# A change to a kernel

A Trainium2 kernel in raw Bass. Each change is traced through the code before it is run; then its result is given, and at the end why.

## The inputs

From the reference program:

~~~python
kernel_name = 'mk_gnn_resnorm_d4_gnn_r8_9682b7'
~~~

The reference program's inputs, by name, type and shape:

~~~text
x: float32 [12500, 128]
src: int32 [200000]
dst: int32 [200000]
L0_gnn_Wl1: float32 [128, 128]
L0_gnn_bl1: float32 [128]
L0_gnn_Wr1: float32 [128, 128]
L0_gnn_br1: float32 [128]
L0_gnn_att1: float32 [128]
L0_gnn_bias1: float32 [128]
L0_gnn_Wl2: float32 [128, 128]
L0_gnn_bl2: float32 [128]
L0_gnn_Wr2: float32 [128, 128]
L0_gnn_br2: float32 [128]
L0_gnn_att2: float32 [128]
L0_gnn_bias2: float32 [128]
L1_gnn_w_weight: float32 [128, 128]
L1_gnn_w_bias: float32 [128]
L1_gnn_a_weight: float32 [256]
L1_gnn_a_bias: float32 [1]
L1_gnn_trans_weight: float32 [128, 256]
L1_gnn_trans_bias: float32 [128]
L1_gnn_ln_gamma: float32 [128]
L1_gnn_ln_beta: float32 [128]
L2_gnn_W1: float32 [1, 256]
L2_gnn_b1: float32 [1]
L2_gnn_W2: float32 [128, 128]
L2_gnn_b2: float32 [128]
L2_gnn_w_ih: float32 [384, 128]
L2_gnn_w_hh: float32 [384, 128]
L2_gnn_b_ih: float32 [384]
L2_gnn_b_hh: float32 [384]
L3_gnn_W_src: float32 [128, 128]
L3_gnn_W_dst: float32 [128, 128]
L3_gnn_attn: float32 [8, 16]
L3_gnn_W_out: float32 [128, 128]
L3_gnn_b_out: float32 [128]
L3_gnn_gamma: float32 [128]
L3_gnn_beta: float32 [128]
~~~

## The kernel

This version passes the check below. Parts that the changes do not touch are left out, as marked.

~~~python
from contextlib import ExitStack
import concourse.bass as bass
from concourse import mybir
F32 = mybir.dt.float32
BF16 = mybir.dt.bfloat16
I32 = mybir.dt.int32
ALU = mybir.AluOpType
ACT = mybir.ActivationFunctionType
AX = mybir.AxisListType
P = 128
NEG = -1.0e30
SLOPE = 0.2
LN_EPS = 1e-5
G = 16
U = 4
PEEL = 2 * U
CH = 4
NCH = G // CH
# ... lines 19 to 26 left out
class Turn:
# ... lines 28 to 31 left out
    def slot(self, lag=0, slots=U):
        return (self.n - lag) % slots
# ... lines 34 to 37 left out
        self.sem, self.each, self.base = sem, each, base
    def at(self, it, k=0, lag=0):
        if isinstance(it, int):
            it = Turn(it)
        value = self.base + self.each * (it.n - lag) + k + 1
        if it.j is None:
            return (self.sem, value) if it.n >= lag else None
        return self.sem, it.j * (self.each * it.per) + value
# ... lines 46 to 48 left out
    def sem(self, it, lag=0):
        n = it if isinstance(it, int) else it.n
        return self.sems[(n - lag) % len(self.sems)]
    def at(self, it, lag=0):
        if isinstance(it, int):
            it = Turn(it)
        value = self.base + self.gain * ((it.n - lag) // len(self.sems) + 1)
        if it.j is None:
            return (self.sem(it, lag), value) if it.n >= lag else None
        return self.sem(it, lag), it.j * (self.gain * it.per // len(self.sems)) + value
# ... lines 59 to 66 left out
        sem = self.sem(name)
# ... lines 68 to 79 left out
        self.sem, self.n = sem, 0
# ... lines 81 to 86 left out
class On:
# ... lines 88 to 92 left out
    def hold_ge(self, point):
        if point is not None:
            self.eng.wait_ge(*point)
            if not isinstance(point[1], int):
                self.eng.sem_inc(self.anchor, 1)
# ... lines 98 to 116 left out
def build(nc, a, out):
# ... lines 118 to 122 left out
    S = SC * P
    NG = S // G
# ... lines 125 to 145 left out
    with ExitStack() as ctx:
# ... lines 147 to 150 left out
        bank = [ctx.enter_context(nc.psum_tensor(f"bank{n}", [P, 512], F32)) for n in range(8)]
        zeros = sb("zeros", [P, 6 * XW])
        ident = sb("ident", [P, P])
# ... lines 154 to 174 left out
        masked = sb("masked", [P, 2, P])
        seg_fwd = sb("seg_fwd", [P, P])
        seg_max = sb("seg_max", [P, P])
        run_max = sb("run_max", [P, P])
# ... lines 179 to 181 left out
        rescale = sb("rescale", [P, 2, P])
        decay_m = sb("decay_m", [P, P])
# ... lines 184 to 187 left out
        later = sb("later", [1, P])
# ... lines 189 to 262 left out
        def tile_set(k):
# ... lines 264 to 266 left out
            return dict(si=f(P, P).bitcast(I32), d=f(2 * P, P), s=f(3 * P, P),
                        rel=f(4 * P, P), sq=f(5 * P, P), sqi=f(6 * P, P).bitcast(I32), lo=f(7 * P, P),
                        st=f(20 * P, W1), hl=f(8 * P, 3 * P // 2).bitcast(BF16),
                        qi=f(12 * P, P).bitcast(I32), q=f(13 * P, P), r=f(14 * P, P), rr=f(15 * P, P),
                        rri=f(16 * P, P).bitcast(I32), rlo=f(17 * P, P), sl=f(18 * P, 2 * P).bitcast(BF16))
        def sp_prep(e, D):
            w = On(e, anchor)
            e.dma_start(ident[:, :], a["c_ident"]).then_inc(consts_in, 16)
# ... lines 275 to 284 left out
            for c in range(SC):
# ... lines 286 to 301 left out
                e.dma_start(step_tab[c * P:(c + 1) * P, :], t["st"]).then_inc(step_saved.sem(c), 16)
# ... lines 303 to 343 left out
        def pe_prep(e, D):
            w = On(e, anchor)
            e.wait_ge(consts_in, 16 * 6)
            for c in range(SC):
                w.wait_ge(key_spread.at(c))
                w.wait_ge(key_copied.at(c, lag=8))
                e.matmul(bank[c % 8][:, 0:P], kcol[:, c * P:(c + 1) * P], ident[:, :], start=True, stop=True
# ... lines 351 to 353 left out
            for c in range(SC):
# ... lines 355 to 360 left out
                e.transpose(bank[c % 2][:, 0:P], t["rel"], ident[:, :])
                e.transpose(bank[c % 2][:, P:2 * P], t["s"], ident[:, :])
                e.transpose(bank[c % 2][:, 2 * P:3 * P], t["q"], ident[:, :]).then_inc(tile_turned.sem, 1)
                if c == COLS_AT - 1:
                    w.wait_ge(edges_made.at(c - 1))
                    w.wait_ge(cols_made.at(0))
                    e.transpose(bank[COLS_AT % 2][0:3 * SC, 0:P], col3[:, :], ident[:, :]).then_inc(cols_turned.sem, 1)
# ... lines 368 to 441 left out
        def dve_prep_tile(e, c):
# ... lines 443 to 453 left out
            own.did(e.memset(t["st"][:, 0:P + 1], NEG))
            w.wait_ge(own.so_far())
            own.did(e.tensor_tensor(t["st"][:, 1:P], t["d"][:, 1:P], t["d"][:, 0:P - 1], ALU.not_equal))
            own.did(e.tensor_scalar(t["st"][:, P + 1:2 * P + 1], t["d"], t["d"][:, 0:1], NEG, ALU.not_equal, ALU.mult))
            own.did(e.tensor_copy(t["st"][:, 2 * P + 1:2 * P + 2], t["rel"][:, 0:1]))
            own.did(e.tensor_scalar(t["st"][:, 2 * P + 2:3 * P + 2], t["d"], t["d"][:, P - 1:P], NEG, ALU.not_equal, ALU.mult))
            w.wait_ge(own.so_far())
            e.tensor_scalar(t["st"][:, 1:P], t["st"][:, 1:P], NEG, None, ALU.mult).then_inc(step_made.sem, 1)
# ... lines 462 to 507 left out
        class Edges:
            def __init__(self, src_rows, heads, vector, saved):
# ... lines 510 to 518 left out
                four = lambda name: counts.events(name, NCH, NG)
# ... lines 520 to 522 left out
                self.gat = [counts.landing(f"rows_in_chunk{c}_slot", U, CH, NG) for c in range(NCH)]
                self.dist, self.side, self.edist = four("distances"), each("side_sums"), four("edge_distances")
                self.onehot_t = four("onehot_by_node")
                self.wide = heads > 1
# ... lines 527 to 530 left out
                if self.wide:
                    self.scaled, self.scaled_ones, self.half = four("scaled_rows"), four("scaled_ones"), one("old_sums_scaled")
                    self.later = one("maxima_of_later_steps")
                    self.later_row, self.run_first = one("later_maxima_row"), one("maxima_up_to_step")
                self.onehot_e = four("onehot_by_edge") if self.wide else each("weighted_onehot")
                self.block, self.acc = four("block_sums"), each("sums_added")
                self.to_steps, self.lasts, self.carried = one("logits_to_steps"), one("lasts_to_row"), one("carry_to_steps")
                self.to_edges, self.to_nodes = one("maxima_to_edges"), one("factors_to_nodes")
# ... lines 539 to 541 left out
                self.cin, self.run, self.drop, self.shifted = one("carry_in"), one("running_maxima"), one("drop"), one("shifted")
                self.less, self.factors = one("decay_less_one"), one("decay_by_node")
                self.masked = one("masked")
                self.zeroing, self.zeroed = [], None
            def w_last(self, it, lag, c):
                return self.onehot_e.at(it, c if self.wide else c * CH + CH - 1, lag)
# ... lines 548 to 551 left out
        def offsets(e, engine, it, lag, at, unit):
            _, v = nc.values_load_multi_w_load_instructions(
                row_sb[0:1, it.slot(lag), at:at + G].bitcast(I32), engines=[engine], min_val=0, max_val=(NB - 1) * unit,
                skip_runtime_bounds_check_because="the blocks are clamped to NB - 1 where the table is made")
            return v
        def sp_edges(e, L):
            w = On(e, anchor)
            def turn(it):
                u, i = it.slot(), it.number()
                w.hold_ge(L.acc.at(it, G - 1, lag=U))
                w.hold_ge(L.tab.at(it, lag=U))
                e.dma_start(edge_sb[:, u, :], edge_tab[bass.ds(i, 1), :, :].rearrange("o p k -> (o p) k")).then_inc(L.tab.sem(it), 16)
                e.dma_start(oh_rows[0:3, u, :], onehot_tab[:, bass.ds(i * (G * P), G * P)]).then_inc(L.tab.sem(it), 16)
                e.dma_start(row_sb[0:1, u, 0:L.rw], L.row_tab[bass.ds(i, 1), :]).then_inc(L.tab.sem(it), 16)
                for hd in range(L.heads):
                    e.dma_start(step_sb[hd * G:(hd + 1) * G, u, 0:L.SW], step_tab[bass.ds(i * G, G), 0:L.SW]).then_inc(L.tab.sem(it), 16)
                if it.j is None:
                    for table, z0, z1 in L.zeroing[it.n::PEEL]:
                        e.dma_start(table[z0 * P:z1 * P, :].rearrange("(p b) f -> p (b f)", p=P), zeros[:, 0:(z1 - z0) * XW]
                                    ).then_inc(L.zeroed, 16)
            turns(e, NG, 0, turn)
        def pool_edges(e, L):
            w = On(e, anchor)
            w.wait_ge(L.opened.at(0))
            def turn(it):
                u = it.slot()
                w.hold_ge(L.tab.at(it))
                for c in range(NCH):
                    w.hold_ge(L.block.at(it, c, lag=U))
                    for g in range(c * CH, (c + 1) * CH):
                        w.hold_ge(L.side.at(it, g - LEAD) if g >= LEAD else L.side.at(it, g + G - LEAD, lag=1))
                        e.indirect_dma_start(rows[:, u, g, 0:L.width], None, L.src_rows,
                                             bass.IndirectOffsetOnAxis(ap=edge_sb[:, u, g:g + 1].bitcast(I32), axis=0)
                                             ).then_inc(L.gat[c].sem(it), 16)
            turns(e, NG, 0, turn)
        def pe_edges(e, L):
            w = On(e, anchor)
            w.wait_ge(L.opened.at(0))
            RW = L.RW
            lt, st, rt_ = bank[6][0:RW, 0:P], bank[6][:, P:P + RW], bank[6][:, P:P + RW]
            y1, y2 = bank[6][0:1, 2 * P:2 * P + RW], bank[6][0:RW, 3 * P:3 * P + 1]
            y0, y3 = bank[6][0:1, 0:RW], bank[6][0:RW, 3 * P + 1:3 * P + 2]
            def distances(it, c, lag):
                if c == 0:
                    w.hold_ge(L.tab.at(it, lag=lag))
                w.wait_ge(L.onehot_t.at(it, c - 1, lag) if c else L.onehot_t.at(it, NCH - 1, lag + 1))
                e.matmul(bank[0][:, :], oh_w[:, :], oh_rows[:, it.slot(lag), c * CH * P:(c + 1) * CH * P],
                         start=True, stop=True).then_inc(L.dist.sem, 1)
            def side(it, c, at):
                w.wait_ge(L.onehot_t.at(it, c))
                if L.vector:
                    w.wait_ge(L.gat[c].at(it))
                    w.wait_ge(L.larger.at(it, c - 2) if c >= 2 else L.larger.at(it, c + 2, lag=1))
                elif c == 0:
                    w.wait_ge(L.score.at(it, lag=1))
                for k in range(CH):
                    g = c * CH + k
                    oh = oh_node(c)[:, k * P:(k + 1) * P]
                    if L.vector:
                        o = bank[2 + c % 2][:, k * P:(k + 1) * P]
                        e.matmul(o, oh, dst_flat[:, bass.ds(at[g], P)], start=True, stop=False)
                        e.matmul(o, ident[:, :], rows[:, it.slot(), g, 0:P], start=False, stop=True).then_inc(L.side.sem, 1)
                    else:
                        e.matmul(bank[2][:, g:g + 1], oh, dst_flat[:, bass.ds(at[g], 1)], start=True, stop=True).then_inc(L.side.sem, 1)
            def block_sums(it, g):
                if L.wide:
                    if g % CH == 0:
                        w.wait_ge(L.onehot_e.at(it, g // CH, lag=2))
                        w.wait_ge(L.scaled.at(it, g // CH, lag=2))
                        w.wait_ge(L.scaled_ones.at(it, g // CH, lag=2))
                else:
                    w.wait_ge(L.onehot_e.at(it, g, lag=2))
                if g % 2 == 0:
                    w.wait_ge(L.acc.at(it, g - 5, lag=2) if g >= 6 else L.acc.at(it, same_bank_last(g), lag=3))
                r = (xw[:, (g // CH) % 2, (g % CH) * AW:(g % CH) * AW + AW] if L.wide else rows[:, it.slot(2), g, 0:XW])
                ins = e.matmul(sum_bank(g)[:, (g % 2) * AW:(g % 2) * AW + L.aw], oh_e[:, g % 8, :], r,
                               start=True, stop=True)
                if g % CH == CH - 1:
                    ins.then_inc(L.block.sem, 1)
            def edge_distances(it, c, lag):
                w.wait_ge(L.w_last(it, lag, c - 1) if c else L.w_last(it, lag + 1, NCH - 1))
                for k in range(CH):
                    g = c * CH + k
# ... lines 635 to 640 stand in the diff
                    w.hold_ge(L.tab.at(it))
                    at = offsets(e, mybir.EngineType.PE, it, 0, G, P)
                    if not L.vector:
                        distances(it, 0, 0)
                for c in range(NCH):
                    if not L.vector and now and c + 1 < NCH:
                        distances(it, c + 1, 0)
                    if now:
                        side(it, c, at)
                    if L.vector and c < 2 and now:
# ... lines 651 to 656 stand in the diff
                    if one and c == 0:
                        w.hold_ge(L.masked.at(it, lag=1))
                        if L.wide:
                            w.hold_ge(L.later.at(it, lag=2))
                        e.transpose(lt, masked[:, it.slot(1, 2), 0:RW], ident[:, :]).then_inc(L.to_steps.sem, 1)
                    if one and c == 1:
                        w.hold_ge(L.back.at(it, lag=1))
                        if L.wide:
                            e.transpose(y0, seg_max[0:RW, 0:1], ident[0:RW, 0:RW])
                        e.transpose(y1, seg_max[0:RW, P - 1:P], ident[0:RW, 0:RW]).then_inc(L.lasts.sem, 1)
                    if one and c == 2:
                        w.hold_ge(L.cin_row.at(it, lag=1))
                        ins = e.transpose(y2, cin_row[:, 0:RW], ident[0:1, 0:1])
                        if L.wide:
# ... lines 671 to 682 stand in the diff
                    elif two:
                        edge_distances(it, c + 1, 2)
            if L.vector:
                distances(Turn(0), 0, 0)
                distances(Turn(0), 1, 0)
            turns(e, NG, 2, turn, ahead=int(L.vector))
        def act_edges(e, L):
            w = On(e, anchor)
            w.wait_ge(L.opened.at(0))
            RW, heads, hw = L.RW, L.heads, L.hw
            def onehot_by_node(it, c, lag):
                w.wait_ge(L.dist.at(it, c, lag))
                w.wait_ge(L.side.at(it, c * CH + CH - 1, lag + 1))
                e.activation(oh_node(c), bank[0][:, :], ACT.Relu, bias=1.0, scale=-1.0).then_inc(L.onehot_t.sem, 1)
            def onehot_by_edge(it, c):
                w.wait_ge(L.edist.at(it, c, lag=2))
                if L.wide:
                    w.wait_ge(L.block.at(it, c - 2, lag=2) if c >= 2 else L.block.at(it, c + 2, lag=3))
                    s = c % 2 * CH
                    e.activation(oh_e[:, s:s + CH, :].rearrange("p s n -> p (s n)"), bank[7][:, :], ACT.Relu,
                                 bias=1.0, scale=-1.0).then_inc(L.onehot_e.sem, 1)
                    return
                if c == 0:
                    w.wait_ge(L.minus.at(it, lag=2))
                for g in range(c * CH, (c + 1) * CH):
                    w.wait_ge(L.block.at(it, c - 2, lag=2) if c >= 2 else L.block.at(it, c + 2, lag=3))
                    e.activation(oh_e[:, g % 8, :], bank[7][:, (g % CH) * P:(g % CH + 1) * P], ACT.Relu,
                                 bias=weight[:, it.slot(2, 2), g:g + 1], scale=minus_w[:, it.slot(2, 2), g:g + 1]
                                 ).then_inc(L.onehot_e.sem, 1)
            def scaled_ones(it, c):
                if c == 0:
                    w.wait_ge(L.exps.at(it, lag=2))
                w.wait_ge(L.block.at(it, c - 2, lag=2) if c >= 2 else L.block.at(it, c + 2, lag=3))
                e.copy(view(xw[:, c % 2, hw:], [(AW, CH), (hw + 1, heads)]),
                       view(weight[:, it.slot(2, 2), c * CH:(c + 1) * CH], [(1, CH), (G, heads)])).then_inc(L.scaled_ones.sem, 1)
            def turn(it):
                now, one, two = it.runs(0, NG), it.runs(1, NG), it.runs(2, NG)
                if now and not L.vector:
                    onehot_by_node(it, 0, 0)
                if two:
                    w.wait_ge(L.shifted.at(it, lag=2))
                    if L.wide:
                        w.wait_ge(L.scaled.at(it, NCH - 1, lag=3))
                        w.wait_ge(L.scaled_ones.at(it, NCH - 1, lag=3))
                    else:
                        w.wait_ge(L.onehot_e.at(it, G - 1, lag=3))
                    e.activation(weight[:, it.slot(2, 2), 0:RW], shifted[:, 0:RW], ACT.Exp).then_inc(L.exps.sem, 1)
                    w.wait_ge(L.exps.at(it, lag=2))
                    e.mul(minus_w[:, it.slot(2, 2), :], weight[:, it.slot(2, 2), 0:G], -1.0).then_inc(L.minus.sem, 1)
                    onehot_by_edge(it, 0)
                for c in range(NCH):
                    if two and L.wide:
                        scaled_ones(it, c)
                    if two and c:
                        onehot_by_edge(it, c)
                    if not L.vector and now and c + 1 < NCH:
                        onehot_by_node(it, c + 1, 0)
                    if now and L.vector:
                        w.wait_ge(L.side.at(it, c * CH + CH - 1))
                        w.wait_ge(L.summed.at(it, c - 2) if c >= 2 else L.summed.at(it, c + 2, lag=1))
                        e.mul(lrelu[:, c % 2, :], bank[2 + c % 2][:, :], SLOPE).then_inc(L.sloped.sem, 1)
                    if L.vector and c < 2 and now:
                        onehot_by_node(it, c + 2, 0)
                    if L.vector and c >= 2 and it.runs(-1, NG):
                        onehot_by_node(it, c - 2, -1)
                if one:
                    w.wait_ge(L.drop.at(it, lag=1))
                    e.activation(cin[0:RW, 2:3], cin[0:RW, 1:2], ACT.Exp).then_inc(L.decay.sem, 1)
            if L.vector:
                onehot_by_node(Turn(0), 0, 0)
                onehot_by_node(Turn(0), 1, 0)
            turns(e, NG, 2, turn, ahead=int(L.vector))
        def dve_edges(e, L):
            w = On(e, anchor)
            RW, heads, hw = L.RW, L.heads, L.hw
            hg = lambda x: x.rearrange("p (h g) -> p h g", h=heads)
            cv = lambda t, k: t[:, 0:heads * (G + 1)].rearrange("o (h k) -> o h k", h=heads)[:, :, k]
            lt, st, rt_ = bank[6][0:RW, 0:P], bank[6][:, P:P + RW], bank[6][:, P:P + RW]
            y1, y2 = bank[6][0:1, 2 * P:2 * P + RW], bank[6][0:RW, 3 * P:3 * P + 1]
            for point in L.saved:
                w.wait_ge(point)
            e.memset(rows[:, :, :, P:XW], 1.0)
            if L.wide:
# ... lines 766 to 787 left out
            def scaled_rows(it, c):
                if not (L.wide and it.runs(2, NG)):
# ... lines 790 to 793 left out
                e.tensor_tensor(view(xw[:, c % 2, :], [(AW, CH), (hw + 1, heads), (1, hw)]),
                                view(rows[:, it.slot(2), c * CH:(c + 1) * CH, :], [(XW, CH), (hw, heads), (1, hw)]),
                                view(weight[:, it.slot(2, 2), c * CH:(c + 1) * CH], [(1, CH), (G, heads), (0, hw)]),
                                ALU.mult).then_inc(L.scaled.sem, 1)
            def add_first(it, g, at):
                if not it.runs(2, NG) or L.wide and g:
# ... lines 800 to 804 left out
                if L.wide:
                    e.tensor_tensor(acc_tmp[:, g % 2, :].rearrange("p (h d) -> p h d", h=heads),
                                    old.rearrange("p (h d) -> p h d", h=heads),
                                    view(rescale[:, it.slot(2, 2), :], [(1, heads), (0, hw + 1)]), ALU.mult
# ... lines 809 to 811 left out
                e.scalar_tensor_tensor(old, old, rescale[:, it.slot(2, 2), g:g + 1], sum_bank(g)[:, (g % 2) * AW:(g % 2) * AW + L.aw],
                                       ALU.mult, ALU.add).then_inc(L.acc.sem, 1)
            def add_second(it, g, at):
                if not (L.wide and it.runs(2, NG)):
# ... lines 816 to 821 left out
            def turn(it):
                now, one, two = it.runs(0, NG), it.runs(1, NG), it.runs(2, NG)
                at = None
                s1 = it.slot(1)
# ... lines 826 to 828 left out
                if two:
                    w.hold_ge(L.tab.at(it, lag=2))
                    at = offsets(e, mybir.EngineType.DVE, it, 2, 0, AW)
                if two:
                    w.wait_ge(L.to_nodes.at(it, lag=2))
                    if L.wide:
                        e.tensor_scalar(rescale[:, it.slot(2, 2), 0:heads], view(st, [(G, heads)]), 1.0, None, ALU.add).then_inc(L.rescaled.sem, 1)
                    else:
                        e.tensor_scalar(rescale[:, it.slot(2, 2), 0:RW], st, 1.0, None, ALU.add).then_inc(L.rescaled.sem, 1)
                add_first(it, 0, at)
                if one:
                    w.wait_ge(L.to_steps.at(it, lag=1))
                    e.tensor_tensor_scan(seg_fwd[0:RW, :], step_sb[0:RW, s1, 0:P], lt, NEG, ALU.add, ALU.max).then_inc(L.fwd.sem, 1)
# ... lines 842 to 871 left out
                if one and L.wide:
                    w.wait_ge(L.lasts.at(it, lag=1))
                    e.tensor_tensor_scan(view(later[0:1, RW - 1:], [(-1, RW)]), view(row_sb[0:1, s1, L.FL0 + RW - 1:], [(-1, RW)]),
                                         view(bank[6][0:1, RW - 1:], [(-1, RW)]), NEG, ALU.add, ALU.max).then_inc(L.later.sem, 1)
# ... lines 876 to 883 left out
                if one and L.wide:
                    w.wait_ge(L.later.at(it, lag=1))
                    w.wait_ge(L.carried.at(it, lag=2))
                    e.tensor_tensor(hg(later_row[:, 0:RW])[:, :, 0:G - 1], hg(later[:, 0:RW])[:, :, 1:G],
# ... lines 888 to 894 left out
                if one:
                    w.wait_ge(L.carried.at(it, lag=1))
                    if L.wide:
# ... lines 898 to 901 left out
                if one:
                    w.wait_ge(L.cin.at(it, lag=1))
                    if L.wide:
                        e.scalar_tensor_tensor(seg_fwd[0:RW, :], step_sb[0:RW, s1, P + 1:2 * P + 1], cin[0:RW, 0:1],
                                               seg_max[0:RW, :], ALU.add, ALU.max).then_inc(L.run_first.sem, 1)
                    else:
                        e.scalar_tensor_tensor(run_max[0:RW, :], step_sb[0:RW, s1, P + 1:2 * P + 1], cin[0:RW, 0:1],
                                               seg_max[0:RW, :], ALU.add, ALU.max).then_inc(L.run.sem, 1)
                add_second(it, 9, at)
                if one and L.wide:
                    w.wait_ge(L.run_first.at(it, lag=1))
                    e.scalar_tensor_tensor(run_max[0:RW, :], step_sb[0:RW, s1, 2 * P + 2:3 * P + 2], cin[0:RW, 4:5],
                                           seg_fwd[0:RW, :], ALU.add, ALU.max).then_inc(L.run.sem, 1)
                times_att(it, 2)
                if one:
                    w.wait_ge(L.run.at(it, lag=1))
                    e.tensor_tensor(cin[0:RW, 1:2], cin[0:RW, 0:1], run_max[0:RW, 0:1], ALU.subtract).then_inc(L.drop.sem, 1)
# ... lines 919 to 923 left out
                if one:
                    w.wait_ge(L.to_edges.at(it, lag=1))
                    w.wait_ge(L.exps.at(it, lag=2))
                    e.tensor_tensor(shifted[:, 0:RW], masked[:, it.slot(1, 2), 0:RW], rt_, ALU.subtract).then_inc(L.shifted.sem, 1)
# ... lines 928 to 934 left out
                if one:
                    w.wait_ge(L.less.at(it, lag=1))
                    e.tensor_scalar(decay_m[0:RW, :], iota[0:RW, :], step_sb[0:RW, s1, 2 * P + 1:2 * P + 2],
                                    cin[0:RW, 3:4], ALU.is_equal, ALU.mult).then_inc(L.factors.sem, 1)
# ... lines 939 to 945 left out
                if now:
                    u = it.slot()
                    if L.vector:
                        w.wait_ge(L.summed.at(it, NCH - 1))
                    else:
                        w.wait_ge(L.side.at(it, G - 1))
                        for c in range(NCH):
# ... lines 953 to 959 left out
                    e.tensor_tensor(hg(masked[:, it.slot(0, 2), 0:RW]), hg(logit[:, 0:RW]),
                                    view(edge_sb[:, u, 2 * G:], [(0, heads), (1, G)]), ALU.add).then_inc(L.masked.sem, 1)
            long_turns(e, NG, 2, turn, 4 * U)
            w.wait_ge(L.acc.at(NG - 1, G - 1))
        class Sources:
            def __init__(self, free, saved):
# ... lines 966 to 974 left out
                four = lambda name: counts.events(name, NCH, NG)
# ... lines 976 to 985 left out
                self.score, self.leaky, self.masked = one("scores"), one("scores_sloped"), one("masked")
# ... lines 987 to 998 left out
        def sp_sources(e, S_):
            w = On(e, anchor)
            w.wait_ge(S_.open.at(0, U - 1))
            def turn(it):
                u, i = it.slot(), it.number()
                w.hold_ge(S_.block.at(it, G - 1, lag=U))
                w.hold_ge(S_.same_made.at(it, G - 1, lag=U))
                w.hold_ge(S_.aim_f.at(it, lag=U))
                w.hold_ge(S_.tab.at(it, lag=U))
# ... lines 1008 to 1012 left out
        def pool_sources(e, S_):
# ... lines 1014 to 1017 left out
            def turn(it):
                if not it.runs(1, NG):
                    return
                for g in range(G):
                    k = g % NSUM
                    if g % 2 == 0:
                        w.hold_ge(S_.ready.at(it, g // 2, lag=1))
                    w.hold_ge(S_.scattered(it, k, g // NSUM - G // NSUM))
                    e.indirect_dma_start(scatter_s[k], bass.IndirectOffsetOnAxis(ap=S_.target[:, it.slot(1), g:g + 1], axis=0),
                                         S_.summed[:, g % 8, :], None, compute_op=ALU.add).then_inc(S_.into[k], 16)
            turns(e, NG, 1, turn)
        def pe_sources(e, S_):
# ... lines 1030 to 1033 left out
            def turn(it):
                now, one = it.runs(0, NG), it.runs(1, NG)
                u, v = it.slot(), it.slot(1)
                if now:
                    w.hold_ge(S_.tab.at(it))
                    at = offsets(e, mybir.EngineType.PE, it, 0, 0, AW)
                for c in range(NCH):
# ... lines 1041 to 1045 left out
                    if now:
                        w.wait_ge(S_.onehot_t.at(it, c - 1) if c else S_.onehot_t.at(it, NCH - 1, lag=1))
# ... lines 1048 to 1058 left out
                    if now:
# ... lines 1060 to 1067 left out
                        for h in (2 * c, 2 * c + 1):
                            w.hold_ge(S_.onehot_t.at(it, c))
                            w.hold_ge(S_.kept.at(it, h - 2) if h >= 2 else S_.kept.at(it, h + 6, lag=1))
# ... lines 1071 to 1076 left out
        def act_sources(e, S_):
# ... lines 1078 to 1081 left out
            def turn(it):
                now, one = it.runs(0, NG), it.runs(1, NG)
                u = it.slot()
                for c in range(NCH):
                    if now:
# ... lines 1087 to 1090 left out
                        w.wait_ge(S_.found.at(it, c - 1) if c else S_.found.at(it, NCH - 1, lag=1))
# ... lines 1092 to 1108 left out
                if now:
                    w.wait_ge(S_.masked.at(it))
                    w.wait_ge(S_.same_made.at(it, G - 1, lag=2))
                    e.activation(weight[:, it.slot(0, 2), 0:G], logit[:, 0:G], ACT.Exp).then_inc(S_.exps.sem, 1)
            turns(e, NG, 1, turn)
        def dve_sources(e, S_):
# ... lines 1115 to 1118 left out
            def turn(it):
                now, one = it.runs(0, NG), it.runs(1, NG)
                u, v = it.slot(), it.slot(1)
                for c in range(NCH):
                    if one:
# ... lines 1124 to 1126 left out
                        for g in range(c * CH, (c + 1) * CH):
                            w.wait_ge(S_.block.at(it, g - 8, lag=1) if g >= 8 else S_.block.at(it, g + 8, lag=2))
                            e.tensor_scalar(S_.same[:, g % 8, :], bank[2][:, (g % CH) * P:(g % CH + 1) * P],
                                            edge_sb[:, v, 3 * G + g:3 * G + g + 1], weight[:, it.slot(1, 2), g:g + 1],
# ... lines 1131 to 1148 left out
                if now:
# ... lines 1150 to 1157 left out
                    e.tensor_tensor(logit[:, 0:G], logit[:, 0:G], edge_sb[:, u, 2 * G:3 * G], ALU.add).then_inc(S_.masked.sem, 1)
# ... lines 1159 to 1235 left out
        def turn_nodes(e, src3, first_bank, sem):
            for q, (lo, hi) in enumerate(HALVES):
                for k in range(lo, hi):
                    ins = e.transpose(bank[first_bank + q][:, (k - lo) * P:(k - lo + 1) * P], src3[:, k, :], ident[:, :])
# ... lines 1240 to 1511 left out
        bias_b3 = flat3(masked).bitcast(BF16)[:, 0:2 * P]
# ... lines 1513 to 1571 left out
        def pe_dense3(e, D):
            w = On(e, anchor)
            w.wait_ge(D.params.at(0))
            for k in range(3):
                e.transpose(bank[k][:, 0:P], wcol(9 + k), ident[:, :]).then_inc(D.weights_turned.sem, 1)
# ... lines 1577 to 1703 left out
        recip_all, minus_recip, no_edges = dst_score[:, :], masked[:, 0, 0:NB], logit[:, 0:NB]
# ... lines 1705 to 1751 left out
        def pe_dense4(e, D):
# ... lines 1753 to 1774 left out
            for k in range(6):
                e.transpose(bank[k][:, 0:P], wcol(WEIGHT_PLACE[k]), ident[:, :]).then_inc(D.weights_turned.sem, 1)
# ... lines 1777 to 1928 left out
        bias_b5 = flat3(masked).bitcast(BF16)[:, 0:P]
# ... lines 1930 to 1976 left out
        def pe_dense5(e, D):
            w = On(e, anchor)
            w.wait_ge(D.params.at(0))
            for t in range(NBT):
# ... lines 1981 to 1987 left out
                for q, (lo, hi) in enumerate(HALVES):
                    o = bank[4 + 2 * (t % 2) + q][:, 0:(hi - lo) * P]
                    e.matmul(o, ones_rows[0:65, :], view(bias_rows5[0:65, :], [(0, hi - lo), (1, P)]), start=True, stop=False)
                    ins = e.matmul(o, ident[:, :], node5(t)[:, lo:hi, :], start=False, stop=False)
# ... lines 1992 to 2162 left out
    arrays.update(x=x, src=src, dst=dst)
# ... lines 2164 to 2181 left out
~~~

## The check

Each version is built for the chip and then run in the instruction-level simulator with its race detector on. The run must end, and the outputs must be finite and agree with the reference within bounds. A version can fail by a data race, a semaphore race, a deadlock, NaN or inf, wrong values, a read of memory that it has not written, or a refusal by the build. The simulator fills memory that was never written with NaN and refuses most reads of bytes that still belong to an earlier tile.

## Change 1, to the kernel above

~~~diff
--- before.py
+++ after.py
@@ -635,6 +635,12 @@
                     ins = e.matmul(bank[7][:, k * P:(k + 1) * P], oh_rows[:, it.slot(lag), g * P:(g + 1) * P], oh_w[:, :],
                                    start=True, stop=True)
                 ins.then_inc(L.edist.sem, 1)
+            def maxima_to_edges(it):
+                w.hold_ge(L.run.at(it, lag=1))
+                e.transpose(rt_, run_max[0:RW, :], ident[0:RW, 0:RW]).then_inc(L.to_edges.sem, 1)
+            def factors_to_nodes(it):
+                w.hold_ge(L.factors.at(it, lag=2))
+                e.transpose(st, decay_m[0:RW, :], ident[0:RW, 0:RW]).then_inc(L.to_nodes.sem, 1)
             def turn(it):
                 now, one, two = it.runs(0, NG), it.runs(1, NG), it.runs(2, NG)
                 if now:
@@ -651,6 +657,10 @@
                         distances(it, c + 2, 0)
                     if L.vector and c >= 2 and it.runs(-1, NG):
                         distances(it, c - 2, -1)
+                    if L.wide and two and c == 0:
+                        factors_to_nodes(it)
+                    if L.wide and one and c == NCH - 1:
+                        maxima_to_edges(it)
                     if two:
                         for g in range(c * CH, (c + 1) * CH):
                             block_sums(it, g)
@@ -671,12 +681,10 @@
                             w.hold_ge(L.later_row.at(it, lag=1))
                             ins = e.transpose(y3, later_row[:, 0:RW], ident[0:1, 0:1])
                         ins.then_inc(L.carried.sem, 1)
-                    if one and c == 3:
-                        w.hold_ge(L.run.at(it, lag=1))
-                        e.transpose(rt_, run_max[0:RW, :], ident[0:RW, 0:RW]).then_inc(L.to_edges.sem, 1)
-                    if two and c == 0:
-                        w.hold_ge(L.factors.at(it, lag=2))
-                        e.transpose(st, decay_m[0:RW, :], ident[0:RW, 0:RW]).then_inc(L.to_nodes.sem, 1)
+                    if not L.wide and one and c == NCH - 1:
+                        maxima_to_edges(it)
+                    if not L.wide and two and c == 0:
+                        factors_to_nodes(it)
                     if c == NCH - 1:
                         if one:
                             edge_distances(it, 0, 1)
~~~

### Trace

1. The diff, hunk by hunk.
- Hunk 1 adds two helpers in `pe_edges`. `maxima_to_edges` holds `L.run` (lag 1), transposes `run_max` into `rt_` and increments `L.to_edges`. `factors_to_nodes` holds `L.factors` (lag 2), transposes `decay_m` into `st` and increments `L.to_nodes`. Both targets are `bank[6][:, P:P + RW]`.
- Hunk 2 calls them, for wide layers, ahead of `block_sums`: factors at c=0, maxima at c=3.
- Hunk 3 leaves the old position, after the c=0..2 transposes, to narrow layers only.
No shape, buffer or semaphore total changes.

2. Names and operands. `rt_`, `st`, `run_max`, `decay_m`, `ident` exist before the helpers run, and the calls match the removed lines. A PE transpose from SBUF to PSUM is legal, fp32 to fp32. Each helper still runs once per step in either kind of layer, so `to_edges` and `to_nodes` keep their counts. Narrow layers keep the old order exactly: `one and c == NCH - 1` is c=3.

3. PE order for a wide layer, turn 2 (now = step 2, one = step 1, two = step 0).
- Before, c=0: side, `block_sums` 0..3 of step 0, `to_steps` of step 1 into `lt` = `bank[6][0:RW, 0:P]`, then `to_nodes` of step 0 into `st`.
- After, c=0: side, `to_nodes` of step 0, `block_sums` 0..3, `to_steps` of step 1.
The two writers of bank 6 have changed places. At c=3, `to_edges` of step 1 now precedes `block_sums` 12..15.

4. Can the early hold on `factors` deadlock? `L.factors` of step 0 is made by DVE in its turn 1, under `if one`. Its chain there needs `to_edges` of step 0, sent by PE at c=3 of turn 1. Nothing in it is printed as needing PE turn 2's block sums. The DVE then has `masked` of step 1, needing PE's turn 1 sides, already issued. The hold is met.

5. Can the early hold on `run` deadlock? DVE issues `run` of step 1 in turn 2 after `add_second(it, 9, at)`. Block 9 belongs to chunk 2, whose sums PE issues at c=2, ahead of the moved transpose. A DVE wait for chunk 3 before `run` would close a cycle, but lines 842 to 901 are partly left out; the printed calls reach g=9 only. `carried` goes out at c=2, so `cin` and `run_first` can proceed. No cycle appears in the printed lines.

6. Does the earlier `st` write overtake the read of `rt_`, the same columns? `shifted` of step 0 reads `rt_` on DVE in turn 1. The `factors` instruction stands later in that DVE turn, and the Trainium skill's PSUM page says that the VectorE queue is strict FIFO. An increment on the later `factors` instruction therefore follows the read of `rt_`. The lost route through `block_sums` (`exps` after `shifted`, then `scaled_ones`) was a second order, no longer needed on this reading.

7. Who reads bank 6 after `to_nodes`? DVE, at the head of turn 2:
`w.wait_ge(L.to_nodes.at(it, lag=2))`, then `e.tensor_scalar(rescale[...], view(st, [(G, heads)]), 1.0, None, ALU.add)`, which increments `L.rescaled`. This reads columns from P on, on all 128 partitions. The next PE write to bank 6 is now `to_steps`, columns 0:P on partitions 0:RW. The columns differ; the bank and the quadrants below RW are the same. The PSUM page says that any two engines on one bank and quadrant at once collide even at disjoint columns, with wrong data for the reader. So the order between these two must be proved.

8. What order did the old code give? PE wrote `lt` first and `st` second. Matmuls complete in program order, so `to_nodes` implied that both writes were done, and the DVE read `st` afterwards. PE's next access of bank 6 is at c=1, under `w.hold_ge(L.back.at(it, lag=1))`, for `back` of step 1, which needs the scan that reads `lt`, and DVE issues that scan after the rescale. The bank was quiet throughout the read.

9. What order does the new code give? Between `to_nodes` and `to_steps` PE meets these waits:
- `block_sums` g=0: `onehot_e`, `scaled`, `scaled_ones` for chunk 0 of step 0, and `acc` at lag 3.
- g=2: `acc` at lag 3 again.
- `to_steps`: `masked` of step 1 and `later` of step 0.
`masked` and `later` come from DVE turn 1, before the rescale. `acc` at lag 3 belongs to an earlier step. `onehot_e` and `scaled_ones` come from ACT, through `exps` and `edist`, neither of which waits for `rescaled` in the printed lines.

10. Could `scaled` of chunk 0 follow the rescale on DVE? The call stands in lines left out. However, the old PE waited for `scaled` chunk 0 in `block_sums(it, 0)` before issuing `to_nodes`, while DVE waited for `to_nodes` before the rescale. Had `scaled_rows(it, 0)` stood after that wait, the passing version would have hung. It therefore stands before the wait and gives no order with the rescale read. `rescaled` itself is waited for nowhere in the printed PE lines.

11. Trips. Turn 0 has neither part; turn 1 has `to_steps` only; turn 2 onward has both until the last step. In every such turn of a wide layer PE may write `lt` while DVE reads `st`. The four block matmuls and ACT's chain often delay PE, yet that is timing, not a semaphore.

12. The c=3 move, for the same bank. `to_edges` waits for `run`, which follows DVE's reads of `y1`, `y2`, `y3`. The next bank 6 write is `to_nodes` in the following turn, behind `factors`. That place closes.

13. Weighing. Deadlock and wrong counts find no printed support. The unordered pair is PE's `lt` transpose against DVE's read of `st` in bank 6, first in turn 2 of a wide layer. The forecast is a PSUM bank conflict reported as a data race; the remaining doubt is an unseen wait in the omitted lines, or a detector that looks only at overlapping columns.

Verdict before the run: it fails with a data race (chance of passing: 25 in 100).

### Result

The version failed with a data race.

~~~text
PsumBankConflict: PSUM bank conflict (core 0): DVE READ(bank6) and the earlier PE WRITE(bank6) both use PSUM bank 6, partitions 0-31, and nothing orders them: the earlier instruction is PE instruction #29947 and engine DVE is only synchronized with PE instructions through #29942.
Prior Instruction I-61104 :  PE Matmult wait:S[maxima_of_later_steps]>=1 out=[dt.float32@bank6_set:[[512, 128], [1, 128]]] in=[dt.float32@ident_set:[[128, 128], [1, 128]], dt.float32@masked_set+128:[[256, 128], [1, 128]]] start_tensor_calc=True stop_tensor_calc=True is_transpose=True tile_size=(128, 128) tile_position=(0, 0)  update:S[logits_to_steps]++1
Current Instruction I-37698 : DVE TensorScalarPtr wait:S[factors_to_nodes]>=313 out=[dt.float32@rescale_set:[[256, 128], [1, 8]]] in=[dt.float32@bank6_set+128:[[512, 128], [16, 8]], 1] op0=AluOpType.add reverse0=False op1=AluOpType.bypass reverse1=False apply_transpose=False is_tensor_scalar_addr=False is_scalar_tensor_tensor=False is_tensor_tensor_scan=False negate_second_output=False  update:S[rescale]++1
~~~

## Trying a fix

Step 9 found this fault. The prior PE instruction #29947 is `to_steps`; DVE's `rescale` read is synchronized only through #29942, the moved `to_nodes`, with four block sums between. `to_steps` must wait for `L.rescaled` of step `it` minus 2; this keeps both early transposes.

~~~diff
--- before.py
+++ after.py
@@ -669,4 +669,5 @@
                         if L.wide:
                             w.hold_ge(L.later.at(it, lag=2))
+                            w.hold_ge(L.rescaled.at(it, lag=2))
                         e.transpose(lt, masked[:, it.slot(1, 2), 0:RW], ident[:, :]).then_inc(L.to_steps.sem, 1)
                     if one and c == 1:
~~~

PE now writes `lt` only after DVE has read `st`, in every wide turn that has both. In turn 1 the point is None and the hold is skipped. The printed DVE wait for `to_steps` follows the rescale, so the hold closes no printed cycle, and no count that is waited for changes. The remaining risk is a left-out DVE wait before `run` that needs the sums of chunk 3, which the first message could have hidden; that seems unlikely. Chance of passing: 85 in 100.

The patched version passed the check.

The run confirms that a hold on `L.rescaled` orders the pair, and that no left-out wait deadlocks behind it in the simulator; the patched version was not run on a chip. The patch cures the fault and keeps both early transposes. It makes `to_steps`, and the PE work queued behind it, wait for the rescale. The order of the two transposes is another place to mend.

## Why change 1 failed

The deciding rule is the one on the Trainium skill's PSUM page: two engines may not use one bank and quadrant at once, even at disjoint columns. Before the change the write order protected these lines: `lt` was issued before `st`, and since MATMULs complete in program order, the wait for `L.to_nodes` covered both writes.

On a chip. A chip could be harmed where the accesses overlap: `PSUM_COLLISION` and wrong data for the reader. Not run there.

The trace in hindsight. Step 7 decided it, with steps 8 and 9, and they hold. Steps 5 and 10 leaned on left-out lines; step 10 inferred the place of `scaled_rows` from the fact that the old order did not hang. The result settles the doubts of step 13: no hidden wait orders the pair, and the detector goes by bank and partitions. The PE write in the message waits for `maxima_of_later_steps`>=1, the first value of `L.later`, which is held at lag 2; so the stop came at the first turn with both parts, turn 2 of a wide layer, as step 13 forecast. The 313 on `factors_to_nodes` fits the same step if `self.base` carries 312 counts from the earlier layers. The patched version keeps both early holds and passed, so the deadlock doubts of steps 4 and 5 close in the simulator.

To carry over. When a PE write to a PSUM bank is moved past another PE write to the same bank, check each read or write of that bank by another engine that waits only on the one now issued first: its wait no longer covers the other write, and disjoint columns in the same quadrant give no protection.
